# A change to a kernel

A Trainium2 kernel in raw Bass. Each change is traced through the code before it is run; then its result is given, and at the end why.

## The inputs

From the reference program:

~~~python
kernel_name = 'mk_seq_postln_d1_jaxref_r8_343fdb'
_drawn_inputs = setup_inputs
def setup_inputs(seed: int=0):
    np.random.seed(seed)
    _w = jnp.asarray
    def _L0_attn_setup():
        import jax, jax.numpy as jnp
        import numpy as np
        NUM_HEADS = 16
        HIDDEN = 128
        HEAD_DIM = HIDDEN // NUM_HEADS
        B, L = (2, 256)
        key = jax.random.key(seed)
        ks = jax.random.split(key, 5)
        scale = 1.0 / np.sqrt(HIDDEN)
        return {'x': jax.random.normal(ks[0], (B, L, HIDDEN), dtype=jnp.float32), 'Wq': jax.random.normal(ks[1], (HIDDEN, HIDDEN), dtype=jnp.float32) * scale, 'Wk': jax.random.normal(ks[2], (HIDDEN, HIDDEN), dtype=jnp.float32) * scale, 'Wv': jax.random.normal(ks[3], (HIDDEN, HIDDEN), dtype=jnp.float32) * scale, 'Wo': jax.random.normal(ks[4], (HIDDEN, HIDDEN), dtype=jnp.float32) * scale}
    _L0_attn_in = _L0_attn_setup()
    def _L0_ffn_setup():
        import jax, jax.numpy as jnp
        import numpy as np
        B, L, D = (2, 128, 128)
        HID, E, K = (256, 8, 2)
        key = jax.random.key(seed)
        ks = jax.random.split(key, 4)
        std = 0.02
        return {'x': jax.random.normal(ks[0], (B, L, D), dtype=jnp.float32), 'router_scale': jnp.ones((D,), dtype=jnp.float32), 'router_w': jax.random.normal(ks[1], (D, E), dtype=jnp.float32) * std, 'gating_w': jax.random.normal(ks[2], (E, 2, HID, D), dtype=jnp.float32) * std, 'linear_w': jax.random.normal(ks[3], (E, HID, D), dtype=jnp.float32) * std, 'per_expert_scale': jnp.ones((E,), dtype=jnp.float32)}
    _L0_ffn_in = _L0_ffn_setup()
    _d = {'L0_attn_x': _L0_attn_in['x'], 'L0_attn_Wq': _L0_attn_in['Wq'], 'L0_attn_Wk': _L0_attn_in['Wk'], 'L0_attn_Wv': _L0_attn_in['Wv'], 'L0_attn_Wo': _L0_attn_in['Wo'], 'L0_ffn_router_scale': _L0_ffn_in['router_scale'], 'L0_ffn_router_w': _L0_ffn_in['router_w'], 'L0_ffn_gating_w': _L0_ffn_in['gating_w'], 'L0_ffn_linear_w': _L0_ffn_in['linear_w'], 'L0_ffn_per_expert_scale': _L0_ffn_in['per_expert_scale']}
    _x0 = _d['L0_attn_x']
    _d['L0_attn_x'] = jax.random.normal(jax.random.fold_in(jax.random.key(seed), 1), (1, 2048, 128), dtype=_x0.dtype)
    del _x0
    return _d
def setup_inputs(seed=0):
    import zlib
    import numpy as np
    out = dict(_drawn_inputs(seed))
    spreads = {'L0_ffn_router_scale': (1.0, 0.6), 'L0_ffn_per_expert_scale': (1.0, 0.6)}
    factors = {'L0_attn_Wq': 3.459,
     'L0_ffn_router_w': 8.0,
     'L0_ffn_gating_w': 8.0,
     'L0_ffn_linear_w': 8.0}
    for name, (base, spread) in spreads.items():
        noise = np.random.default_rng([zlib.crc32(name.encode()), seed]).standard_normal(out[name].shape)
        drawn = base * np.exp(spread * noise) if base else spread * noise
        out[name] = jnp.asarray(drawn.astype(out[name].dtype))
    for name, factor in factors.items():
        out[name] = (out[name] * factor).astype(out[name].dtype)
    return out
~~~

## The kernel

This version passes the check below. Parts that the changes do not touch are left out, as marked.

~~~python
from contextlib import ExitStack
import concourse.bass as bass
from concourse import mybir
from concourse.alu_op_type import AluOpType as ALU
F32 = mybir.dt.float32
F32R = mybir.dt.float32r
I32 = mybir.dt.int32
U32 = mybir.dt.uint32
ACT = mybir.ActivationFunctionType
AX = mybir.AxisListType
P = 128
D = 128
T = 2048
CHUNKS = T // P
GROUP = 4
GROUPS = CHUNKS // GROUP
PAIR = 2
PAIRS = CHUNKS // PAIR
H, HD = 16, 8
HE = HD + 1
KV = H * HE * HD
HEADS = [(0, 6), (6, 12), (12, 16)]
E, K, HID = 8, 2, 256
HB = HID // P
REGION = T + P
SPARE = E * REGION
BUFS = 8
FULL = T * K // P
TILES = FULL + E - 1
ROUNDS, REST = divmod(TILES, BUFS)
NSPARE = TILES - FULL
PADS = E + NSPARE
ROW = D + 2
LN_EPS, RMS_EPS, DEN_MIN = 1e-5, 1e-6, 1e-6
BELOW = -3.0e38
CONST = {}
# ... lines 37 to 41 left out
NCONST = _at
class Steps:
    def __init__(self, eng, sem):
        self.eng, self.sem, self.base, self.n = eng, sem, 0, 0
    def start(self, base):
        self.base, self.n = base, 0
    def ready(self, last=0):
        self.eng.wait_ge(self.sem, self.base + self.n - last)
    def did(self, ins):
        ins.then_inc(self.sem, 1)
        self.n += 1
    def chain(self, ins):
        self.did(ins)
        self.ready()
def build(nc, xT, x, wqkv, wo, rw, rscale, pes, gate_w, lin_w, consts, out):
    zbuf = nc.dram_tensor("zbuf", (SPARE + NSPARE * P, ROW), F32, kind="Internal").ap()
    both = nc.dram_tensor("both", (K * T + PADS * P, D), F32, kind="Internal").ap()
    with ExitStack() as ctx:
        def sb(name, shape, dt=F32):
            return ctx.enter_context(nc.sbuf_tensor(name, shape, dt))
        def bank(name, shape):
            return ctx.enter_context(nc.psum_tensor(name, shape, F32))
        def sem(name):
            return ctx.enter_context(nc.semaphore(name))
        C = sb("C", [P, NCONST])
        def const(name):
            a, b = CONST[name]
            return C[:, a:b]
# ... lines 70 to 73 left out
        w_r = sb("w_r", [P, E])
# ... lines 75 to 95 left out
        pads = sb("pads", [P, PADS, ROW])
        zero = sb("zero", [P, H * HE])
        y = sb("y", [P, GROUP + 1, D])
        zs = sb("zs", [P, GROUP, D])
        junk = sb("junk", [P, 2, D])
        rows = sb("rows", [P, GROUP, K, ROW])
        zT = sb("zT", [P, GROUP, P])
        lgs = sb("lgs", [P, GROUP, E])
        ysum = sb("ysum", [P, GROUP])
        negm = sb("negm", [P, GROUP])
        ssq = sb("ssq", [P, GROUP])
        vare = sb("vare", [P, GROUP])
        rstd = sb("rstd", [P, GROUP])
# ... lines 109 to 114 left out
        R = {n: sb("r_" + n, [P, GROUP, E]) for n in names}
# ... lines 116 to 119 left out
        comb12 = sb("comb12", [P, K, GROUP, E])
        tok = sb("tok", [P, K * GROUP])
        rank = sb("rank", [P, 2, GROUP, E])
        base = sb("base", [P, GROUP + 1, E])
        pos12 = sb("pos12", [P, K, GROUP, E])
        slot_f = sb("slot_f", [P, K * GROUP])
        slot = sb("slot", [P, K * GROUP], I32)
        cnt_i = sb("cnt_i", [P, E], I32)
        nt_f = sb("nt_f", [P, E])
        nt_i = sb("nt_i", [P, E], I32)
        nt_s = sb("nt_s", [P, E], I32)
        ntile = sb("ntile", [P, E])
        cumA = sb("cumA", [P, E])
        cumB = sb("cumB", [P, E])
# ... lines 134 to 159 left out
        B = [bank(f"bank{i}", [P, 512]) for i in range(8)]
        qkv_ps = B[0]
        pre_ps = B[2:5]
        state_ps = B[5][:, 0:H * HE]
        turn_ps = B[1]
        qT_ps, oT_ps = B[1][:, 0:P], B[1][:, P:2 * P]
        inter_ps, rank_ps = B[6][:, 0:H * HE], B[6][:, 256:256 + 2 * GROUP * E]
        y_ps, lg_ps = B[7][:, 0:D], B[7][:, 256:256 + GROUP * E]
# ... lines 168 to 179 left out
        act_in = sem("act_in")
# ... lines 181 to 203 left out
        z_done = sem("z_done")
        zsq_done = sem("zsq_done")
        v_z_done = sem("v_z_done")
        v_zsq_done = sem("v_zsq_done")
        zTp_done = sem("zTp_done")
        zT_done = sem("zT_done")
        lg_done = sem("lg_done")
# ... lines 211 to 219 left out
        rows_done = sem("rows_done")
        route_done = sem("route_done")
        scattered = sem("scattered")
# ... lines 223 to 249 left out
        res_done = sem("res_done")
        res2_done = sem("res2_done")
        stored = sem("stored")
        pads_done = sem("pads_done")
        scatter_go = sem("scatter_go")
        dve_steps = sem("dve_steps")
        def exists(g, m):
            return not isinstance(g, int) or 0 <= GROUP * g + m < CHUNKS
        def groups(eng, step, start=lambda g: None):
            for m in range(-2, 2):
                step(0, m, None)
            for m in range(2, 6):
                step(0, m, None)
            with eng.Fori(1, GROUPS - 1) as g:
                start(g)
                for m in range(2, 6):
                    step(g, m, m - 2)
            start(GROUPS - 1)
            for m in range(2, 6):
                step(GROUPS - 1, m, m - 2)
        def at(k):
            return slice(k, k + 1) if isinstance(k, int) else bass.ds(k, 1)
        def after(eng, signal, count):
            if not (isinstance(count, int) and count <= 0):
                eng.wait_ge(signal, count)
        def tiles(eng, *stages):
            def step(k, n, rounds=0):
                for lag, stage in stages:
                    if not isinstance(k, int) or 0 <= k - lag < TILES:
                        stage(k - lag, (n - lag) % BUFS, rounds + (n - lag) // BUFS)
            for k in range(REST):
                step(k, k)
            with eng.Fori(0, ROUNDS) as i:
                for b in range(BUFS):
                    step(BUFS * i + (REST + b), REST + b, i)
            for k in range(TILES, TILES + max(lag for lag, _ in stages)):
                step(k, k)
        block = ctx.enter_context(nc.Block())
        @block.sync
        def _(sp):
# ... lines 290 to 293 left out
                    sp.dma_start(C[:, :], consts).then_inc(c_loaded, 16)
            sp.dma_start(w_o[:, :], wo).then_inc(wr_loaded, 16)
            sp.dma_start(w_rs[:, :], rscale).then_inc(z_saved, 16)
            sp.dma_start(pes_b[:, :], pes).then_inc(wr_loaded, 16)
            sp.dma_start(xs[:, :, :], x.rearrange("(c p) d -> p c d", p=P)).then_inc(x_loaded, 16)
            def save_z(g):
                if isinstance(g, int) and g == GROUPS - 1:
                    sp.wait_ge(z_done, GROUP * g + GROUP // 2)
                    sp.wait_ge(v_z_done, GROUP // 2)
                else:
                    sp.wait_ge(z_done, GROUP * g + GROUP)
                sp.dma_start(zall[:, bass.ds(GROUP * g, GROUP), :], zs[:, :, :]).then_inc(z_saved, 16)
            def load(g):
                for j in range(GROUP):
                    n = GROUP * g + j
                    sp.wait_ge(qkv_done, n - GROUP + 1)
                    sp.dma_start(xTs[:, j, :], xT[:, bass.ds(n * P, P)]).then_inc(xT_loaded[j], 16)
                if not isinstance(g, int):
                    save_z(g - 2)
# ... lines 313 to 325 left out
            for e in range(E):
                sp.reg_load(end, cnt_i[0:1, e:e + 1])
                at = sp.snap(end, min_val=0, max_val=SPARE - P)
                sp.dma_start(zbuf[bass.ds(at, P), :], pads[:, e, :]).then_inc(padded, 16)
            sp.dma_start(zbuf[SPARE:, :].rearrange("(b p) r -> p b r", p=P), pads[:, E:, :]).then_inc(padded, 16)
            sp.wait_ge(table_done, 1)
            first_rows = []
# ... lines 333 to 336 left out
            sp.wait_ge(padded, 16 * (E + 1))
            sp.wait_ge(scattered, 16 * (K * CHUNKS + 1))
            for b in range(BUFS):
                sp.dma_start(zin[:, b, :], zbuf[bass.ds(first_rows[b], P), :]).then_inc(zin_loaded[b], 16)
# ... lines 341 to 347 left out
            for k in range(BUFS * ROUNDS, TILES):
# ... lines 349 to 351 left out
                sp.wait_ge(placed[b], 16 * ROUNDS)
                sp.dma_start(zin[:, b, :], zbuf[bass.ds(at_row, P), :]).then_inc(zin_loaded[b], 16)
            for b in range(BUFS):
                sp.wait_ge(placed[b], 16 * (ROUNDS + (b < REST)))
# ... lines 356 to 367 left out
        def _(pool):
            pool.dma_start(w_r0[:, :], rw).then_inc(scattered, 16)
            pool.memset(v1[:, :, :], 1.0).then_inc(pool_set_up, 1)
            pool.memset(pads[:, :, :], 0.0).then_inc(pool_set_up, 1)
            pool.wait_ge(c_loaded, 16)
            pool.wait_ge(pool_set_up, 2)
            pool.tensor_copy(pads[:, :, D + 1].bitcast(I32), const("pad"))\
                .then_inc(pads_done, 1)
            def outer(g, m):
                n, s = GROUP * g + m, m % GROUP
                pool.wait_ge(phi_done, n + 1)
                after(pool, pre_done, 3 * (n - GROUP + 1))
                a = v1[:, s, :].rearrange("p (h e) -> p h e", e=HE).unsqueeze(3).to_broadcast([P, H, HE, HD])
                b = qk[:, s, D:2 * D].rearrange("p (h d) -> p h d", d=HD).unsqueeze(2).to_broadcast([P, H, HE, HD])
                pool.tensor_tensor(kv[:, s, :].rearrange("p (h e d) -> p h e d", e=HE, d=HD), a, b,
                                   ALU.mult).then_inc(kv_done, 1)
            def norm_pow(g):
                pool.wait_ge(vare_done, g + 1)
                pool.tensor_tensor(rstd[:, :], vare[:, :], const("half"), ALU.pow).then_inc(rstd_done, 1)
            def rms_pow(g):
                pool.wait_ge(zsqe_done, g + 1)
                pool.tensor_tensor(rrms[:, :], zsqe[:, :], const("half"), ALU.pow).then_inc(rrms_done, 1)
            def scatter(g, part=range(GROUP)):
                pool.wait_ge(route_done, g + 1)
                pool.wait_ge(rows_done, GROUP * g + GROUP)
                for j in part:
                    for r in range(K):
                        c = r * GROUP + j
                        pool.indirect_dma_start(
                            zbuf, bass.IndirectOffsetOnAxis(ap=slot[:, c:c + 1].bitcast(U32), axis=0),
                            rows[:, j, r, :], None).then_inc(scattered, 16)
            def step(g, m, route):
                if route == 0:
                    if g >= 2:
                        scatter(g - 2, (0,))
                    norm_pow(g - 1)
                if route == 2:
                    rms_pow(g - 1)
                if exists(g, m + 2):
                    outer(g, m + 2)
                if route == 0 and g >= 2:
                    scatter(g - 2, (1,))
                if route == 2 and g >= 2:
                    scatter(g - 2, (2, 3))
            for m in range(-2, 2):
                step(0, m, None)
            for g in range(GROUPS):
                for m in range(2, 6):
                    step(g, m, m - 2 if g else None)
            last = GROUPS - 1
            norm_pow(last)
            scatter(last - 1, (0, 1))
            rms_pow(last)
            scatter(last - 1, (2, 3))
            scatter(last)
            def place(k, b):
                pool.wait_ge(yout_done, k + 1)
                pool.sem_inc(scatter_go, 1)
                pool.indirect_dma_start(
                    both, bass.IndirectOffsetOnAxis(ap=zin[:, b, D + 1:D + 2].bitcast(U32), axis=0),
                    yout[:, b, :], None).then_inc(placed[b], 16)
            with pool.Fori(0, ROUNDS) as i:
                for b in range(BUFS):
# ... lines 431 to 433 left out
            def power(g):
                c = slice(PAIR * g, PAIR * g + PAIR)
                pool.wait_ge(fvar_done, g + 1)
                pool.tensor_tensor(frs[:, c], fvar[:, c], const("half")[:, 0:PAIR], ALU.pow).then_inc(frs_done, 1)
            for g in range(PAIRS):
                c = slice(PAIR * g, PAIR * g + PAIR)
                if g % 2:
                    pool.wait_ge(pl_loaded[g], 16)
                    pool.tensor_tensor(s1[:, c, :], pl[:, c, 0, :], pl[:, c, 1, :], ALU.add).then_inc(s1_done, 1)
                if g >= 2:
                    power(g - 2)
# ... lines 445 to 447 left out
        def _(pe):
            def project(g, m):
                n = GROUP * g + m
                pe.wait_ge(xT_loaded[m % GROUP], 16 * (g + m // GROUP + 1))
                after(pe, act_in, 3 * n)
                pe.matmul(qkv_ps[:, 0:3 * D], xTs[:, m % GROUP, :], w_qkv[:, :], start=True, stop=True)\
                  .then_inc(qkv_done, 1)
            def prefix(g, m):
                n, s = GROUP * g + m, m % GROUP
                pe.wait_ge(phi_done, n + 1)
                after(pe, oT_done, n - 1)
                pe.transpose(qT_ps, qk[:, s, 0:D], const("ident")).then_inc(qTp_done, 1)
                pe.wait_ge(kv_done, n + 1)
                for b, (h0, h1) in enumerate(HEADS):
                    after(pe, pre_used, 3 * (n - 1) + b + 1 if not isinstance(g, int) or n else 0)
                    c0, c1 = h0 * HE * HD, h1 * HE * HD
                    pe.matmul(pre_ps[b][:, 0:c1 - c0], const("tri"), kv[:, s, c0:c1], start=True, stop=True)\
                      .then_inc(pre_done, 1)
            def state(g, m):
                n, s = GROUP * g + m, m % GROUP
                pe.wait_ge(state_used, n + 1)
                pe.matmul(state_ps, qk[:, s, D:2 * D], v1[:, s, :], start=False, stop=False,
                          skip_group_check=True).then_inc(state_done, 1)
                pe.wait_ge(qT_done, n + 1)
                after(pe, inter_used, n)
                pe.matmul(inter_ps, qT[:, m % 2, :], state_m[:, m % 2, :], start=True, stop=True)\
                  .then_inc(inter_done, 1)
            def turn_o(g, m):
                n = GROUP * g + m
                pe.wait_ge(o_done, n + 1)
                pe.wait_ge(qT_done, n + 2 if exists(g, m + 1) else CHUNKS)
                pe.transpose(oT_ps, o[:, m % 2, :], const("ident")).then_inc(oTp_done, 1)
            def put_out(g, m):
                n = GROUP * g + m
                pe.wait_ge(oT_done, n + 1)
                after(pe, y_used, n)
                pe.matmul(y_ps, oT[:, m % 2, :], w_o[:, :], start=True, stop=False)
                pe.matmul(y_ps, const("ident"), xs[:, at(n), :].rearrange("p c d -> p (c d)"), start=False, stop=True).then_inc(y_done, 1)
            def turn_z(g):
                last = isinstance(g, int) and g == GROUPS - 1
                pe.wait_ge(z_done, GROUP * g + (GROUP // 2 if last else GROUP))
                for i in range(GROUP):
                    if last and i == GROUP // 2:
                        pe.wait_ge(v_z_done, GROUP // 2)
                    t = pe.transpose(turn_ps[:, i * P:(i + 1) * P], zs[:, i, :], const("ident"))
                t.then_inc(zTp_done, 1)
            def logits(g):
                pe.wait_ge(zT_done, g + 1)
                for i in range(GROUP):
                    t = pe.matmul(lg_ps[:, E * i:E * i + E], zT[:, i, :], w_r[:, :], start=True, stop=True)
                t.then_inc(lg_done, 1)
            def ranks(g):
                pe.wait_ge(ind_done, g + 1)
                flat = R["ind"][:, :, :].rearrange("p c e -> p (c e)")
                n = GROUP * E
                pe.matmul(rank_ps[:, 0:n], const("stri"), flat, start=True, stop=True).then_inc(rank_done, 1)
                pe.matmul(rank_ps[:, n:2 * n], const("ones"), flat, start=True, stop=True).then_inc(rank_done, 1)
            def clear_state():
                pe.wait_ge(c_loaded, 16)
                pe.wait_ge(set_up, 1)
                pe.matmul(state_ps, zero[:, 0:P], zero[:, :], start=True, stop=False, skip_group_check=True)\
                  .then_inc(state_zero, 1)
            pe.wait_ge(w_loaded, 16)
            def step(g, m, route):
                if route == 2:
                    if exists(g, m - 1):
                        prefix(g, m - 1)
                    if exists(g, m + 2):
                        project(g, m + 2)
                    pe.wait_ge(qT_done, GROUP * g + m if exists(g, m - 1) else CHUNKS)
                    turn_z(g - 1)
                    if exists(g, m - 1):
                        state(g, m - 1)
                    pe.wait_ge(y_used, GROUP * g + m - 2 if exists(g, m - 3) else CHUNKS)
                    logits(g - 1)
                    if exists(g, m - 2):
                        turn_o(g, m - 2)
                        pe.wait_ge(lgs_done, g)
                        put_out(g, m - 2)
                    return
                first = isinstance(g, int) and g == 0 and m == 1
                if exists(g, m + 2) and not first:
                    project(g, m + 2)
                if isinstance(g, int) and g == 0 and m == -1:
                    clear_state()
                if exists(g, m - 1):
                    prefix(g, m - 1)
                if first:
                    project(g, m + 2)
                if exists(g, m - 2):
                    turn_o(g, m - 2)
                if route == 3 and exists(g, m - 1):
                    pe.wait_ge(inter_used, GROUP * g + m - 1)
                    ranks(g - 1)
                    pe.wait_ge(rank_used, g)
                if exists(g, m - 1):
                    state(g, m - 1)
                if exists(g, m - 2):
                    if isinstance(g, int) and g == 0 and m == 2:
                        pe.wait_ge(set_up, 3)
                        pe.wait_ge(wr_loaded, 32)
                        pe.wait_ge(x_loaded, 16)
                    put_out(g, m - 2)
                if route == 3 and not exists(g, m - 1):
                    ranks(g - 1)
            groups(pe, step)
            last = GROUPS - 1
            turn_z(last)
            logits(last)
            ranks(last)
            expert = [pe.alloc_register(f"expert{b}") for b in range(4)]
            def look_up(k, b):
                pe.reg_load(expert[b % 4], tile_e[0:1, at(k)])
            def expert_of(b):
                return pe.snap(expert[b % 4], min_val=0, max_val=E - 1)
            def turn_in(k, b, rnd):
                pe.wait_ge(zin_loaded[b], 16 * (rnd + 1))
                pe.transpose(zinT_ps[b % 2][:, 0:P], zin[:, b, 0:D], const("ident")).then_inc(zinTp_done, 1)
            def gates(k, b, rnd):
                e = expert_of(b)
                hi, lo = w_hi[:, bass.ds(e, 1), :], w_lo[:, bass.ds(e, 1), :]
                hi, lo = (w.rearrange("p e h -> p (e h)") for w in (hi, lo))
                pe.wait_ge(zin_lo_done, k + 1)
                g = gate_ps[b % 2][:, :]
                pe.matmul(g, zin_hi[:, b % 2, :], hi, start=True, stop=False)
                pe.matmul(g, zin_hi[:, b % 2, :], lo, start=False, stop=False)
                pe.matmul(g, zin_lo[:, b % 2, :], hi, start=False, stop=True).then_inc(gate_done, 1)
                if not isinstance(k, int) or k + 1 < TILES:
                    look_up(k + 1, b + 1)
            def output(k, b, rnd):
                e = expert_of(b)
                pe.wait_ge(actT_done, k + 1)
                for h in range(HB):
                    mm = pe.matmul(yout_ps[b % 2][:, 0:D], actT[:, b % 2, h, :],
                                   w_l[:, bass.ds(e * (HB * D) + h * D, D)], start=(h == 0), stop=(h == HB - 1))
                mm.then_inc(yp_done, 1)
            def turn_act(k, b, rnd):
                pe.wait_ge(act_done, k + 1)
                for h in range(HB):
                    mm = pe.transpose(actT_ps[b % 2][:, h * P:(h + 1) * P], act[:, b % 2, h * P:(h + 1) * P],
                                      const("ident"))
                mm.then_inc(actTp_done, 1)
            pe.wait_ge(w_lo_done, E)
            pe.wait_ge(wl_loaded, 16)
            pe.wait_ge(table_done, 1)
            pe.wait_ge(route_done, GROUPS)
            look_up(0, 0)
            tiles(pe, (0, turn_in), (1, gates), (3, output), (2, turn_act))
        @block.scalar
        def _(ac):
            def inputs(g, m):
                n = GROUP * g + m
                ac.wait_ge(qkv_done, n + 1)
                after(ac, phi_done, n - 1)
                ac.activation(eqk[:, m % 2, :], qkv_ps[:, 0:2 * D], ACT.Exp).then_inc(act_in, 1)
                ac.activation(rqk[:, m % 2, :], qkv_ps[:, 0:2 * D], ACT.Relu).then_inc(act_in, 1)
                after(ac, state_done, n - GROUP + 1)
                after(ac, kv_done, n - GROUP + 1)
                ac.activation(v1[:, m % GROUP, :].rearrange("p (h e) -> p h e", e=HE)[:, :, 0:HD],
                              qkv_ps[:, 2 * D:3 * D].rearrange("p (h d) -> p h d", d=HD),
                              ACT.Copy).then_inc(act_in, 1)
            def copy_qT(g, m):
                n = GROUP * g + m
                ac.wait_ge(qTp_done, n + 1)
                after(ac, inter_done, n - 1)
                ac.copy(qT[:, m % 2, :], qT_ps).then_inc(qT_done, 1)
            def copy_oT(g, m):
                n = GROUP * g + m
                ac.wait_ge(oTp_done, n + 1)
                after(ac, y_done, n - 1)
                ac.copy(oT[:, m % 2, :], oT_ps).then_inc(oT_done, 1)
            def copy_y(g, m, aside):
                n, s = GROUP * g + m, m % GROUP
                ac.wait_ge(y_done, n + 1)
                after(ac, negm_done, g + m // GROUP)
                ac.activation(y[:, GROUP if aside else s, :], y_ps, ACT.Identity, accum_out=ysum[:, s:s + 1]).then_inc(y_used, 1)
            def spread(g):
                ac.wait_ge(negm_done, g + 1)
                after(ac, y_moved, g)
                for i in range(GROUP):
                    after(ac, ssq_done, GROUP * g + i)
                    ac.activation(junk[:, 0, :], y[:, i, :], ACT.Square, bias=negm[:, i:i + 1],
                                  accum_out=ssq[:, i:i + 1]).then_inc(ssq_done, 1)
            def normalise(g, chunks=range(GROUP)):
                ac.wait_ge(shift_done, g + 1)
                ac.wait_ge(rstd_done, g + 1)
                after(ac, rows_done, GROUP * g)
                ac.wait_ge(z_saved, 16 * (g + 1))
                for i in chunks:
                    ac.activation(zs[:, i, :], y[:, i, :], ACT.Identity, bias=shift[:, i:i + 1],
                                  scale=rstd[:, i:i + 1]).then_inc(z_done, 1)
            def move_y(g):
                ac.wait_ge(z_done, GROUP * g + GROUP)
                ac.wait_ge(y_used, GROUP * g + GROUP + 1)
                ac.copy(y[:, 0, :], y[:, GROUP, :]).then_inc(y_moved, 1)
            def squares(g, chunks=range(GROUP)):
                for i in chunks:
                    ac.wait_ge(z_done, GROUP * g + i + 1)
                    after(ac, zsq_done, GROUP * g + i)
                    ac.activation(junk[:, 1, :], zs[:, i, :], ACT.Square,
                                  accum_out=zsq[:, i:i + 1]).then_inc(zsq_done, 1)
            def copy_zT(g):
                ac.wait_ge(zTp_done, g + 1)
                ac.copy(zT[:, :, :].rearrange("p c t -> p (c t)"), turn_ps[:, :]).then_inc(zT_done, 1)
            def copy_logits(g):
                ac.wait_ge(lg_done, g + 1)
                ac.copy(lgs[:, :, :].rearrange("p c e -> p (c e)"), lg_ps).then_inc(lgs_done, 1)
            def fill_rows(g):
                if isinstance(g, int) and g == GROUPS - 1:
                    ac.wait_ge(v_z_done, GROUP // 2)
                ac.wait_ge(scattered, 16 * (K * GROUP * g + 1))
                for i in range(GROUP):
                    ac.activation(rows[:, i, :, 0:D], zs[:, i, :].unsqueeze(1).to_broadcast([P, K, D]),
                                  ACT.Copy).then_inc(rows_done, 1)
            def exp_logits(g):
                ac.wait_ge(dlog_done, g + 1)
                ac.activation(R["elog"][:, :, :], R["dlog"][:, :, :], ACT.Exp).then_inc(elog_done, 1)
            def split_weights(i):
                ac.wait_ge(wg_loaded[i], 16)
                for e in range(i * E // GROUP, (i + 1) * E // GROUP):
                    ac.copy(w_hi[:, e, :], w_g[:, e, :]).then_inc(w_hi_done, 1)
            ac.preload_act_table_set("exp_and_others")
            ac.wait_ge(pool_set_up, 1)
            def step(g, m, route):
                if route == 1:
                    if exists(g, m - 1):
                        copy_qT(g, m - 1)
                    if exists(g, m - 2):
                        copy_oT(g, m - 2)
                    normalise(g - 1)
                    if exists(g, m - 3):
                        move_y(g - 1)
                    if exists(g, m + 2):
                        inputs(g, m + 2)
                elif route == 2:
                    if exists(g, m - 1):
                        copy_qT(g, m - 1)
                    squares(g - 1)
                    copy_zT(g - 1)
                    if exists(g, m + 2):
                        inputs(g, m + 2)
                    copy_logits(g - 1)
                    if exists(g, m - 2):
                        copy_oT(g, m - 2)
                else:
                    if exists(g, m + 2):
                        inputs(g, m + 2)
                    if exists(g, m - 1):
                        copy_qT(g, m - 1)
                    if exists(g, m - 2):
                        copy_oT(g, m - 2)
                if route == 0:
                    spread(g - 1)
                if exists(g, m - 2):
                    copy_y(g, m - 2, route == 0)
                if route == 2:
                    exp_logits(g - 1)
                if route == 3:
                    if not exists(g, m - 1):
                        spread(g)
                    fill_rows(g - 1)
                if isinstance(g, int) and g == 0 and m >= 2:
                    split_weights(m - 2)
            groups(ac, step)
            last = GROUPS - 1
            ahead = range(GROUP // 2)
            normalise(last, ahead)
            squares(last, ahead)
            copy_zT(last)
            copy_logits(last)
            exp_logits(last)
            ac.preload_act_table_set("gelu_apprx_tanh_and_others")
            fill_rows(last)
            def split_zin(k, b, rnd):
                ac.wait_ge(zinTp_done, k + 1)
                ac.copy(zin_hi[:, b % 2, :], zinT_ps[b % 2][:, 0:P]).then_inc(zin_hi_done, 1)
            def gelu_gate(k, b, rnd):
                ac.wait_ge(gate_done, k + 1)
                ac.activation(gelu[:, b % 2, :], gate_ps[b % 2][:, 0:HID], ACT.Gelu_apprx_tanh).then_inc(gelu_done, 1)
            def copy_actT(k, b, rnd):
                ac.wait_ge(actTp_done, k + 1)
                ac.copy(actT[:, b % 2, :, :].rearrange("p h t -> p (h t)"), actT_ps[b % 2][:, 0:HID])\
                  .then_inc(actT_done, 1)
            tiles(ac, (0, split_zin), (1, gelu_gate), (2, copy_actT))
            def spread2(g):
                ac.wait_ge(fneg_done, g + 1)
                for i in range(PAIR * g, PAIR * g + PAIR):
                    if i:
                        ac.wait_ge(fssq_done, i)
                    ac.activation(junk[:, 0, :], s2[:, i, :], ACT.Square, bias=fneg[:, i:i + 1],
                                  accum_out=fssq[:, i:i + 1]).then_inc(fssq_done, 1)
            def scale2(g):
                i = PAIR * g + 1
                ac.wait_ge(fshift_done, g + 1)
                ac.wait_ge(frs_done, g + 1)
                ac.activation(res[:, i, :], s2[:, i, :], ACT.Identity, bias=fshift[:, i:i + 1],
                              scale=frs[:, i:i + 1]).then_inc(res2_done, 1)
# ... lines 745 to 751 left out
        def _(ve):
# ... lines 753 to 762 left out
            def heads(t, n=H):
                return t.rearrange("p (h e) -> p h e", e=HE)
            def features(g, m):
                n, s = GROUP * g + m, m % GROUP
                ve.wait_ge(act_in, 3 * (n + 1))
                after(ve, state_done, n - GROUP + 1)
                after(ve, kv_done, n - GROUP + 1)
                ve.scalar_tensor_tensor(out=qk[:, s, :], in0=eqk[:, m % 2, :], scalar=1.0, in1=rqk[:, m % 2, :],
                                        op0=ALU.min, op1=ALU.add).then_inc(phi_done, 1)
            def mask_state(g, m):
                n = GROUP * g + m
                if isinstance(g, int) and n < 1:
                    ve.wait_ge(state_zero, 1)
                else:
                    ve.wait_ge(state_done, n)
                after(ve, inter_done, n - 1)
                ve.tensor_tensor(state_m[:, m % 2, :], state_ps, const("block"), ALU.mult).then_inc(state_used, 1)
# ... lines 780 to 819 left out
            def by_token(t):
                return t.unsqueeze(2).to_broadcast([P, GROUP, E])
            def by_rank(t):
                return t.unsqueeze(1).to_broadcast([P, K, GROUP, E])
            def tt(out, a, b, op, last=0):
                st.ready(last)
                st.did(ve.tensor_tensor(out, a, b, op))
            def ts(out, a, s1, s2, op0, op1=None, last=0):
                st.ready(last)
                st.did(ve.tensor_scalar(out, a, s1, s2, op0) if op1 is None else
                       ve.tensor_scalar(out, a, s1, s2, op0, op1))
            def reduce(out, a, op, last=0):
                st.ready(last)
                st.did(ve.tensor_reduce(out, a, AX.X, op))
            def inverse(out, a, last=0):
                st.ready(last)
                st.did(ve.reciprocal(out, a))
            def copy(out, a, last=0):
                st.ready(last)
                st.did(ve.tensor_copy(out, a))
            desc = const("desc").rearrange("p (c e) -> p c e", e=E)
            A = {n: t[:, :, :] for n, t in R.items()} | {n: t[:, :] for n, t in R1.items()}
            rank_of, tot_of = rank[:, 0], rank[:, 1]
            def mean_and_variance(g, i):
                if i == 1:
                    ve.wait_ge(y_used, GROUP * g + GROUP)
                    ve.tensor_scalar(negm[:, :], ysum[:, :], -1.0 / D, None, ALU.mult).then_inc(negm_done, 1)
                if i == 4:
                    ve.wait_ge(ssq_done, GROUP * g + GROUP)
                    ve.tensor_scalar(vare[:, :], ssq[:, :], 1.0 / D, LN_EPS, ALU.mult, ALU.add)\
                      .then_inc(vare_done, 1)
                if i == 8:
                    ve.wait_ge(rstd_done, g + 1)
                    ve.wait_ge(negm_done, g + 1)
                    ve.tensor_tensor(shift[:, :], negm[:, :], rstd[:, :], ALU.mult).then_inc(shift_done, 1)
            def choose(g, i):
                if i == 1:
                    if isinstance(g, int) and g == GROUPS - 1:
                        ve.wait_ge(zsq_done, GROUP * g + GROUP // 2)
                        ve.wait_ge(v_zsq_done, GROUP // 2)
                    else:
                        ve.wait_ge(zsq_done, GROUP * g + GROUP)
                    ve.tensor_scalar(zsqe[:, :], zsq[:, :], D * RMS_EPS, None, ALU.add).then_inc(zsqe_done, 1)
                if i == 3:
                    ve.wait_ge(lgs_done, g + 1)
                    ve.wait_ge(rrms_done, g + 1)
                    tt(A["logit"], lgs[:, :, :], by_token(rrms[:, :]), ALU.mult)
                if i == 4:
                    reduce(A["m1"], A["logit"], ALU.max)
                    tt(A["eq1"], A["logit"], by_token(A["m1"]), ALU.is_equal)
                if i == 5:
                    tt(A["key1"], A["eq1"], desc, ALU.mult)
                    reduce(A["k1"], A["key1"], ALU.max)
                if i == 6:
                    tt(A["ind1"], desc, by_token(A["k1"]), ALU.is_equal)
                    ve.tensor_tensor(A["dlog"], A["logit"], by_token(A["m1"]), ALU.subtract).then_inc(dlog_done, 1)
                    st.ready()
                    st.did(ve.scalar_tensor_tensor(out=A["rest"], in0=A["ind1"], scalar=BELOW, in1=A["logit"],
                                                   op0=ALU.mult, op1=ALU.add))
                if i == 7:
                    reduce(A["m2"], A["rest"], ALU.max)
                    tt(A["eq2"], A["rest"], by_token(A["m2"]), ALU.is_equal)
                if i == 8:
                    tt(A["key2"], A["eq2"], desc, ALU.mult)
                    reduce(A["k2"], A["key2"], ALU.max)
                    tt(A["ind2"], desc, by_token(A["k2"]), ALU.is_equal)
                    st.ready()
                    ve.tensor_tensor(A["ind"], A["ind1"], A["ind2"], ALU.add).then_inc(ind_done, 1)
            def weigh_and_place(g, i):
                if i == 0:
# ... lines 890 to 914 left out
                    tt(A["combs"], A["comb"], pes_b[:, :].unsqueeze(1).to_broadcast([P, GROUP, E]), ALU.mult, last=1)
                    tt(base[:, 4, :], tot_of[:, 3, :], base[:, 3, :], ALU.add, last=1)
                if i == 7:
                    tt(comb12[:, :, :, :], by_rank(A["combs"]), ind12[:, :, :, :], ALU.mult, last=1)
                    tt(A["pos"], rank_of, base[:, 0:GROUP, :], ALU.add, last=1)
                if i == 8:
                    ve.wait_ge(scattered, 16 * (K * GROUP * g + 1))
                    reduce(rows[:, :, :, D].rearrange("p c r -> p r c"), comb12[:, :, :, :], ALU.add, last=1)
                    tt(pos12[:, :, :, :], by_rank(A["pos"]), ind12[:, :, :, :], ALU.mult, last=1)
                    copy(rows[:, :, :, D + 1].bitcast(I32).rearrange("p c r -> p r c"),
                         tok[:, :].rearrange("p (r c) -> p r c", c=GROUP), last=1)
                    reduce(slot_f[:, :].rearrange("p (r c) -> p r c", c=GROUP), pos12[:, :, :, :], ALU.add, last=1)
                    ts(tok[:, :], tok[:, :], float(K * GROUP * P), None, ALU.add, last=1)
                    copy(slot[:, :], slot_f[:, :], last=1)
                    st.ready()
                    ve.tensor_copy(base[:, 0, :], base[:, GROUP, :]).then_inc(route_done, 1)
            parts = (mean_and_variance, lambda g, i: None, choose, weigh_and_place)
            def step(g, m, route):
                def between(i):
                    if route is not None:
                        parts[route](g - 1, i)
                if route == 0 and (not isinstance(g, int) or g > 1):
                    ve.wait_ge(route_done, g - 1)
                if exists(g, m - 1):
                    attend(g, m - 1, between)
                else:
                    if exists(g, m + 2):
                        features(g, m + 2)
                    if isinstance(g, int) and g == 0 and m == 0:
                        mask_state(0, 0)
                    for i in range(9):
                        if route == 3 and i in (2, 8):
                            mean_and_variance(g, i // 2)
                        between(i)
            ROUTE_STEPS = 12 + 21
# ... lines 950 to 952 left out
            st.start(lead + ROUTE_STEPS * last)
            ve.wait_ge(route_done, last)
            mean_and_variance(last, 8)
            behind = range(GROUP // 2, GROUP)
            ve.wait_ge(shift_done, GROUPS)
            ve.wait_ge(rows_done, GROUP * last)
            ve.wait_ge(z_saved, 16 * (last + 1))
            for i in behind:
                ve.tensor_scalar(zs[:, i, :], y[:, i, :], rstd[:, i:i + 1], shift[:, i:i + 1], ALU.mult,
                                 ALU.add).then_inc(v_z_done, 1)
            for i in behind:
                ve.wait_ge(v_z_done, i - GROUP // 2 + 1)
                if i > GROUP // 2:
                    ve.wait_ge(v_zsq_done, i - GROUP // 2)
                ve.scalar_tensor_tensor(out=junk[:, 0, :], in0=zs[:, i, :], scalar=1.0, in1=zs[:, i, :],
                                        op0=ALU.mult, op1=ALU.mult,
                                        accum_out=zsq[:, i:i + 1]).then_inc(v_zsq_done, 1)
            for part in parts[1:]:
                for i in range(9):
                    part(last, i)
            ve.wait_ge(route_done, GROUPS)
            assert st.n == ROUTE_STEPS, st.n
            ve.tensor_copy(cnt_i[:, :], base[:, 0, :]).then_inc(cnt_done, 1)
            st.chain(ve.scalar_tensor_tensor(out=nt_f[:, :], in0=base[:, 0, :], scalar=float(P - 1),
                                             in1=const("ebase"), op0=ALU.add, op1=ALU.subtract))
            st.chain(ve.tensor_copy(nt_i[:, :], nt_f[:, :]))
            st.chain(ve.tensor_scalar(nt_s[:, :], nt_i[:, :], P.bit_length() - 1, None, ALU.arith_shift_right))
# ... lines 980 to 1005 left out
            def rest_zin(k, b, rnd):
                ve.wait_ge(zin_hi_done, k + 1)
                ve.tensor_tensor(zin_lo[:, b % 2, :], zinT_ps[b % 2][:, 0:P], zin_hi[:, b % 2, :].bitcast(F32),
                                 ALU.subtract).then_inc(zin_lo_done, 1)
            def activate(k, b, rnd):
                ve.wait_ge(gelu_done, k + 1)
                ve.scalar_tensor_tensor(out=act[:, b % 2, :], in0=gelu[:, b % 2, :], scalar=zin[:, b, D:D + 1],
                                        in1=gate_ps[b % 2][:, HID:2 * HID], op0=ALU.mult, op1=ALU.mult)\
                  .then_inc(act_done, 1)
            def take(k, b, rnd):
                ve.wait_ge(yp_done, k + 1)
                ve.tensor_copy(yout[:, b, :], yout_ps[b % 2][:, 0:D]).then_inc(yout_done, 1)
            tiles(ve, (0, rest_zin), (3, take), (1, activate))
            ve.wait_ge(z_saved, 16 * (GROUPS + 1))
            def total(g):
                c = slice(PAIR * g, PAIR * g + PAIR)
                if g % 2:
                    ve.wait_ge(s1_done, g // 2 + 1)
                else:
                    ve.wait_ge(pl_loaded[g], 16)
                    ve.tensor_tensor(s1[:, c, :], pl[:, c, 0, :], pl[:, c, 1, :], ALU.add).then_inc(s1v_done, 1)
                    ve.wait_ge(s1v_done, g // 2 + 1)
                for i in range(PAIR * g, PAIR * g + PAIR):
                    ve.scalar_tensor_tensor(out=s2[:, i, :], in0=s1[:, i, :], scalar=1.0, in1=zall[:, i, :],
                                            op0=ALU.mult, op1=ALU.add,
                                            accum_out=fsum[:, i:i + 1]).then_inc(fsum_done, 1)
            def means(g):
                c = slice(PAIR * g, PAIR * g + PAIR)
                ve.wait_ge(fsum_done, PAIR * (g + 1))
                ve.tensor_scalar(fneg[:, c], fsum[:, c], -1.0 / D, None, ALU.mult).then_inc(fneg_done, 1)
            def variances(g):
                c = slice(PAIR * g, PAIR * g + PAIR)
                ve.wait_ge(fssq_done, PAIR * (g + 1))
                ve.tensor_scalar(fvar[:, c], fssq[:, c], 1.0 / D, LN_EPS, ALU.mult, ALU.add).then_inc(fvar_done, 1)
            def scale(g):
                i = PAIR * g
                ve.wait_ge(frs_done, g + 1)
                ve.wait_ge(fneg_done, g + 1)
                ve.tensor_tensor(fshift[:, i + 1:i + 2], fneg[:, i + 1:i + 2], frs[:, i + 1:i + 2],
                                 ALU.mult).then_inc(fshift_done, 1)
                ve.tensor_scalar(res[:, i, :], s2[:, i, :], fneg[:, i:i + 1], frs[:, i:i + 1], ALU.add,
                                 ALU.mult).then_inc(res_done, 1)
# ... lines 1048 to 1057 left out
def constants():
# ... lines 1059 to 1061 left out
    def put(name, v):
        a, b = CONST[name]
        c[:, a:b] = v
# ... lines 1065 to 1069 left out
    put("desc", np.tile(E - np.arange(E), GROUP)[None, :])
# ... lines 1071 to 1076 left out
def kernel(**inputs):
# ... lines 1078 to 1097 left out
    args = [nc.dram_tensor("in_" + k, v.shape, F32, kind="ExternalInput").ap() for k, v in arrays.items()]
    out = nc.dram_tensor("out_0", (T, D), F32, kind="ExternalOutput").ap()
# ... lines 1100 to 1103 left out
~~~

## The check

Each version is built for the chip and then run in the instruction-level simulator with its race detector on. The run must end, and the outputs must be finite and agree with the reference within bounds. A version can fail by a data race, a semaphore race, a deadlock, NaN or inf, wrong values, a read of memory that it has not written, or a refusal by the build. The simulator fills memory that was never written with NaN and refuses most reads of bytes that still belong to an earlier tile.

## Change 1, to the kernel above

~~~diff
--- before.py
+++ after.py
@@ -99,6 +99,7 @@
         zs = sb("zs", [P, GROUP, D])
         junk = sb("junk", [P, 2, D])
         rows = sb("rows", [P, GROUP, K, ROW])
+        last_rows = sb("last_rows", [P, GROUP, K, ROW])
         zT = sb("zT", [P, GROUP, P])
         lgs = sb("lgs", [P, GROUP, E])
         ysum = sb("ysum", [P, GROUP])
@@ -253,6 +254,10 @@
         pads_done = sem("pads_done")
         scatter_go = sem("scatter_go")
         dve_steps = sem("dve_steps")
+        def is_last(g):
+            return isinstance(g, int) and g == GROUPS - 1
+        def rows_of(g):
+            return last_rows if is_last(g) else rows
         def exists(g, m):
             return not isinstance(g, int) or 0 <= GROUP * g + m < CHUNKS
         def groups(eng, step, start=lambda g: None):
@@ -297,7 +302,7 @@
             sp.dma_start(pes_b[:, :], pes).then_inc(wr_loaded, 16)
             sp.dma_start(xs[:, :, :], x.rearrange("(c p) d -> p c d", p=P)).then_inc(x_loaded, 16)
             def save_z(g):
-                if isinstance(g, int) and g == GROUPS - 1:
+                if is_last(g):
                     sp.wait_ge(z_done, GROUP * g + GROUP // 2)
                     sp.wait_ge(v_z_done, GROUP // 2)
                 else:
@@ -389,13 +394,13 @@
                 pool.tensor_tensor(rrms[:, :], zsqe[:, :], const("half"), ALU.pow).then_inc(rrms_done, 1)
             def scatter(g, part=range(GROUP)):
                 pool.wait_ge(route_done, g + 1)
-                pool.wait_ge(rows_done, GROUP * g + GROUP)
                 for j in part:
+                    pool.wait_ge(rows_done, GROUP * g + j + 1)
                     for r in range(K):
                         c = r * GROUP + j
                         pool.indirect_dma_start(
                             zbuf, bass.IndirectOffsetOnAxis(ap=slot[:, c:c + 1].bitcast(U32), axis=0),
-                            rows[:, j, r, :], None).then_inc(scattered, 16)
+                            rows_of(g)[:, j, r, :], None).then_inc(scattered, 16)
             def step(g, m, route):
                 if route == 0:
                     if g >= 2:
@@ -416,9 +421,9 @@
                     step(g, m, m - 2 if g else None)
             last = GROUPS - 1
             norm_pow(last)
-            scatter(last - 1, (0, 1))
+            scatter(last - 1, (0,))
             rms_pow(last)
-            scatter(last - 1, (2, 3))
+            scatter(last - 1, (1, 2, 3))
             scatter(last)
             def place(k, b):
                 pool.wait_ge(yout_done, k + 1)
@@ -484,16 +489,29 @@
                 pe.matmul(y_ps, oT[:, m % 2, :], w_o[:, :], start=True, stop=False)
                 pe.matmul(y_ps, const("ident"), xs[:, at(n), :].rearrange("p c d -> p (c d)"), start=False, stop=True).then_inc(y_done, 1)
             def turn_z(g):
-                last = isinstance(g, int) and g == GROUPS - 1
-                pe.wait_ge(z_done, GROUP * g + (GROUP // 2 if last else GROUP))
+                pe.wait_ge(z_done, GROUP * g + GROUP)
                 for i in range(GROUP):
-                    if last and i == GROUP // 2:
-                        pe.wait_ge(v_z_done, GROUP // 2)
                     t = pe.transpose(turn_ps[:, i * P:(i + 1) * P], zs[:, i, :], const("ident"))
                 t.then_inc(zTp_done, 1)
             def logits(g):
                 pe.wait_ge(zT_done, g + 1)
                 for i in range(GROUP):
+                    t = pe.matmul(lg_ps[:, E * i:E * i + E], zT[:, i, :], w_r[:, :], start=True, stop=True)
+                t.then_inc(lg_done, 1)
+            def turn_last_z():
+                pe.wait_ge(z_done, CHUNKS - GROUP // 2)
+                for i in range(GROUP // 2):
+                    t = pe.transpose(turn_ps[:, i * P:(i + 1) * P], zs[:, i, :], const("ident"))
+                t.then_inc(zTp_done, 1)
+                pe.wait_ge(v_z_done, GROUP // 2)
+                pe.wait_ge(act_in, 3 * CHUNKS)
+                for i in range(GROUP // 2, GROUP):
+                    t = pe.transpose(qkv_ps[:, i * P:(i + 1) * P], zs[:, i, :], const("ident"))
+                t.then_inc(zTp_done, 1)
+            def last_logits():
+                for i in range(GROUP):
+                    if i % (GROUP // 2) == 0:
+                        pe.wait_ge(zT_done, GROUPS + i // (GROUP // 2))
                     t = pe.matmul(lg_ps[:, E * i:E * i + E], zT[:, i, :], w_r[:, :], start=True, stop=True)
                 t.then_inc(lg_done, 1)
             def ranks(g):
@@ -552,8 +570,8 @@
                     ranks(g - 1)
             groups(pe, step)
             last = GROUPS - 1
-            turn_z(last)
-            logits(last)
+            turn_last_z()
+            last_logits()
             ranks(last)
             expert = [pe.alloc_register(f"expert{b}") for b in range(4)]
             def look_up(k, b):
@@ -649,15 +667,22 @@
             def copy_zT(g):
                 ac.wait_ge(zTp_done, g + 1)
                 ac.copy(zT[:, :, :].rearrange("p c t -> p (c t)"), turn_ps[:, :]).then_inc(zT_done, 1)
+            def copy_last_zT():
+                for half, turned in enumerate((turn_ps, qkv_ps)):
+                    chunks = slice(half * GROUP // 2, (half + 1) * GROUP // 2)
+                    ac.wait_ge(zTp_done, GROUPS + half)
+                    ac.copy(zT[:, chunks, :].rearrange("p c t -> p (c t)"),
+                            turned[:, chunks.start * P:chunks.stop * P]).then_inc(zT_done, 1)
             def copy_logits(g):
                 ac.wait_ge(lg_done, g + 1)
                 ac.copy(lgs[:, :, :].rearrange("p c e -> p (c e)"), lg_ps).then_inc(lgs_done, 1)
             def fill_rows(g):
-                if isinstance(g, int) and g == GROUPS - 1:
+                if is_last(g):
                     ac.wait_ge(v_z_done, GROUP // 2)
-                ac.wait_ge(scattered, 16 * (K * GROUP * g + 1))
+                else:
+                    ac.wait_ge(scattered, 16 * (K * GROUP * g + 1))
                 for i in range(GROUP):
-                    ac.activation(rows[:, i, :, 0:D], zs[:, i, :].unsqueeze(1).to_broadcast([P, K, D]),
+                    ac.activation(rows_of(g)[:, i, :, 0:D], zs[:, i, :].unsqueeze(1).to_broadcast([P, K, D]),
                                   ACT.Copy).then_inc(rows_done, 1)
             def exp_logits(g):
                 ac.wait_ge(dlog_done, g + 1)
@@ -713,7 +738,7 @@
             ahead = range(GROUP // 2)
             normalise(last, ahead)
             squares(last, ahead)
-            copy_zT(last)
+            copy_last_zT()
             copy_logits(last)
             exp_logits(last)
             ac.preload_act_table_set("gelu_apprx_tanh_and_others")
@@ -854,7 +879,7 @@
                     ve.tensor_tensor(shift[:, :], negm[:, :], rstd[:, :], ALU.mult).then_inc(shift_done, 1)
             def choose(g, i):
                 if i == 1:
-                    if isinstance(g, int) and g == GROUPS - 1:
+                    if is_last(g):
                         ve.wait_ge(zsq_done, GROUP * g + GROUP // 2)
                         ve.wait_ge(v_zsq_done, GROUP // 2)
                     else:
@@ -918,16 +943,18 @@
                     tt(comb12[:, :, :, :], by_rank(A["combs"]), ind12[:, :, :, :], ALU.mult, last=1)
                     tt(A["pos"], rank_of, base[:, 0:GROUP, :], ALU.add, last=1)
                 if i == 8:
-                    ve.wait_ge(scattered, 16 * (K * GROUP * g + 1))
-                    reduce(rows[:, :, :, D].rearrange("p c r -> p r c"), comb12[:, :, :, :], ALU.add, last=1)
+                    to = rows_of(g)
+                    if not is_last(g):
+                        ve.wait_ge(scattered, 16 * (K * GROUP * g + 1))
+                    reduce(to[:, :, :, D].rearrange("p c r -> p r c"), comb12[:, :, :, :], ALU.add, last=1)
                     tt(pos12[:, :, :, :], by_rank(A["pos"]), ind12[:, :, :, :], ALU.mult, last=1)
-                    copy(rows[:, :, :, D + 1].bitcast(I32).rearrange("p c r -> p r c"),
+                    copy(to[:, :, :, D + 1].bitcast(I32).rearrange("p c r -> p r c"),
                          tok[:, :].rearrange("p (r c) -> p r c", c=GROUP), last=1)
                     reduce(slot_f[:, :].rearrange("p (r c) -> p r c", c=GROUP), pos12[:, :, :, :], ALU.add, last=1)
                     ts(tok[:, :], tok[:, :], float(K * GROUP * P), None, ALU.add, last=1)
-                    copy(slot[:, :], slot_f[:, :], last=1)
-                    st.ready()
-                    ve.tensor_copy(base[:, 0, :], base[:, GROUP, :]).then_inc(route_done, 1)
+                    copy(base[:, 0, :], base[:, GROUP, :], last=1)
+                    st.ready(2)
+                    ve.tensor_copy(slot[:, :], slot_f[:, :]).then_inc(route_done, 1)
             parts = (mean_and_variance, lambda g, i: None, choose, weigh_and_place)
             def step(g, m, route):
                 def between(i):
@@ -970,7 +997,7 @@
             for part in parts[1:]:
                 for i in range(9):
                     part(last, i)
-            ve.wait_ge(route_done, GROUPS)
+            st.ready()
             assert st.n == ROUTE_STEPS, st.n
             ve.tensor_copy(cnt_i[:, :], base[:, 0, :]).then_inc(cnt_done, 1)
             st.chain(ve.scalar_tensor_tensor(out=nt_f[:, :], in0=base[:, 0, :], scalar=float(P - 1),
~~~

### Trace

1. The hunks in order.
- `last_rows` is a new SBUF buffer [P, 4, 2, 130] fp32, 4160 bytes per partition.
- `is_last` and `rows_of` are helpers; `rows_of(3)` is `last_rows`.
- `save_z` has its test renamed.
- `scatter` waits `rows_done` per chunk j and reads `rows_of(g)`.
- The Pool tail splits `scatter(last - 1)` as (0,), then `rms_pow(last)`, then (1, 2, 3).
- `turn_z` loses its last-group branch. `turn_last_z` turns chunks 0, 1 into `turn_ps` (bank 1) and chunks 2, 3 into `qkv_ps` (bank 0). `last_logits` waits `zT_done` twice.
- `copy_last_zT` makes two copies, each raising `zT_done`.
- `fill_rows` writes `rows_of(g)` and skips the `scattered` wait for the last group.
- `weigh_and_place` at i == 8 skips the `scattered` wait for the last group, writes `rows_of(g)`, and swaps the order of the `base` and `slot` copies.
- The tail's `ve.wait_ge(route_done, GROUPS)` becomes `st.ready()`.

2. Constants: CHUNKS = 16, GROUP = 4, GROUPS = 4, last = 3. Is the symbolic g of a loop ever taken for the last group? `groups` runs `Fori(1, GROUPS - 1)`, so g is 1 and 2, and routing handles g - 1. Group 3's routing is called after `groups` with the int 3, and Pool uses a Python range. `is_last` selects exactly group 3 on ACT, DVE and Pool.

3. `last_rows`: who writes what Pool sends? ACT `fill_rows(3)` writes columns 0:D, with `rows_done` going from 13 to 16. DVE writes columns D and D + 1 at i == 8. `scatter(3)` waits `route_done` >= 4 and, for j, `rows_done` >= 13 + j. All 130 columns of each row are written under that name first. The whole-buffer growth is about 4 KiB; the total cannot be formed from the printed lines.

4. Per-chunk wait in `scatter`: for g = 0, j = 0 it waits `rows_done` >= 1, for j = 3 it waits 4. ACT fills i in order, so chunk j is present. For g = 2 the last wait is 12. No count is missed.

5. PE: does `turn_last_z` meet the right values? Groups 0 to 2 raise `zTp_done` to 3. The first half raises it to 4 and the second to 5; `copy_last_zT` waits 4, then 5. `zT_done` goes 3, 4, 5, and `last_logits` waits 4 at i = 0 and 5 at i = 2. `z_done` >= 14 is met by 12 plus the two of `normalise(last, ahead)`. No cycle: the second half needs `v_z_done` >= 2 from DVE and `act_in` >= 48, both independent of the first half's copy.

6. Banks: PE writes bank 0 columns 256:512 while ACT may read bank 1, so the two differ. Earlier readers of bank 0 are ACT's three `inputs` instructions per chunk, 48 in all, and `pe.wait_ge(act_in, 3 * CHUNKS)` covers them. The second half writes bank 0 while nothing else reads it, because ACT's read waits for `zTp_done` >= 5. Each transpose is 128 columns, so it stays within the 512-column bank. Fine.

7. The order swap on DVE. `reduce(slot_f)`, `ts(tok)` and `copy(base)` each count once; `st.ready(2)` then waits for all but the last two, which includes the `slot_f` reduce and the `rows` index copy before it. The count is unchanged: the `slot` copy leaves the steps and the `base` copy joins, so the assertion on `ROUTE_STEPS` still holds. The tail's `st.ready()` waits for the `base` copy before `cnt_i` reads `base`. Fine for these reads.

8. What did the dropped DVE wait guard? The old line was `ve.wait_ge(scattered, 16 * (K * GROUP * g + 1))`; for g = 3 that is 16 * 25 = 400, meaning `w_r0`'s load and all 24 scatters of groups 0, 1 and 2 have landed. It stood ahead of the writes to `rows`, and also ahead of the write to `slot`. `rows` has been given a second buffer. `slot` has not: `slot = sb("slot", [P, K * GROUP], I32)` is one buffer, and each `indirect_dma_start` in `scatter` takes its offsets from `slot[:, c:c + 1]` whatever the group.

9. Is the group-3 write of `slot` ordered after the group-2 reads by some other path? Pool's tail runs `norm_pow(3)`, `scatter(2, (0,))`, `rms_pow(3)`, `scatter(2, (1, 2, 3))`, `scatter(3)`. The latest Pool signal that DVE needs in group 3 is `rrms_done` >= 4, in `choose` at i == 3. That is raised by `rms_pow(3)`, which sits before the six indirect DMAs of chunks 1, 2 and 3. Those six have c = 1, 5, 2, 6, 3, 7.

10. Other paths into DVE: `zsq_done`, `rows_done` (>= 12, from `fill_rows(2)`, which waited `scattered` >= 272 only), `lgs_done`, `dlog`/`elog_done` and `rank_done` come from ACT and PE, and `z_saved` from SP's DMAs. ACT's `fill_rows(3)` no longer waits `scattered`, and it comes after `exp_logits` anyway. PE's `turn_last_z`, `last_logits` and `ranks(3)` wait nothing raised by a scatter. Lines 890 to 914 of `weigh_and_place` are left out; the printed ones hold a `scattered` wait only under `if not is_last(g)`. So nothing printed orders `ve.tensor_copy(slot[:, :], slot_f[:, :])` of group 3 against Pool's six reads.

11. Does issue order help even for chunk 0? Its two DMAs are issued before `rms_pow(3)`, yet the Trainium skill's DMA page says the ordering a kernel author has is the completion semaphore, and no wait on `scattered` remains here. Chunks 1 to 3 are worse: they are not even issued before `rrms_done`. If the write came first, rows of group 2 would go to group 3's slots, but the unordered access itself comes ahead of that.

12. Remaining places. `fill_rows(3)` without its wait writes only `last_rows`, which no earlier DMA reads, so that removal closes. `tok` is read by the index copy before `ts` on the same in-order count. Groups 0 to 2 keep their `scattered` waits, so `slot` is guarded there: for g = 2, 16 * 17 covers groups 0 and 1.

13. Ranking: the `slot` overwrite in group 3 is an unordered write against indirect DMA offset reads of group 2, present on every schedule because no semaphore path joins them. Wrong scatter destinations could follow only if timing were unlucky. Waits and counts elsewhere close, so the forecast is a data race on `slot`; a wait on `scattered` in the unseen lines would be the only escape.

Verdict before the run: it fails with a data race (chance of passing: 6 in 100).

### Result

The version failed with a data race.

~~~text
RaceCondition: Single-core race (core 0)
WRITE(slot) without proper synchronization with prior op READ(slot) that updates scattered to 288, but this WRITE only waited on scattered >= 272.
Prior Instruction I-638 :  PL DMACopy out=[dt.float32@zbuf_set:[[130, 18304], [1, 130]]] in=[dt.float32@rows_set:[[1040, 128], [1, 130]], dt.uint32@slot_set:[[8, 128], [1, 1]], R[Pool_last_index_636]] queue=qPoolDynamic mode=Copy oob_is_err=True cce_op=AluOpType.bypass single_packet=False ant_dge_precooked=False  update:S[scattered]+=16
Current Instruction I-3195 : DVE TensorCopy wait:S[dve_steps]>=131 out=[dt.int32@slot_set:[[8, 128], [1, 8]]] in=[dt.float32@slot_f_set:[[8, 128], [1, 8]]]  update:S[route_done]++1
~~~

## Trying a fix

Steps 8 to 10 found this. Read I-638, raising `scattered` to 288 = 16 * 18, is group 2's first scatter; write I-3195 is group 3's `slot` copy, whose last `scattered` wait was group 2's 272 = 16 * 17. A second `slot` buffer keeps that wait removed.

~~~diff
--- before.py
+++ after.py
@@ -126,4 +126,5 @@
         slot_f = sb("slot_f", [P, K * GROUP])
         slot = sb("slot", [P, K * GROUP], I32)
+        last_slot = sb("last_slot", [P, K * GROUP], I32)
         cnt_i = sb("cnt_i", [P, E], I32)
         nt_f = sb("nt_f", [P, E])
@@ -259,4 +260,6 @@
         def rows_of(g):
             return last_rows if is_last(g) else rows
+        def slot_of(g):
+            return last_slot if is_last(g) else slot
         def exists(g, m):
             return not isinstance(g, int) or 0 <= GROUP * g + m < CHUNKS
@@ -400,5 +403,5 @@
                         c = r * GROUP + j
                         pool.indirect_dma_start(
-                            zbuf, bass.IndirectOffsetOnAxis(ap=slot[:, c:c + 1].bitcast(U32), axis=0),
+                            zbuf, bass.IndirectOffsetOnAxis(ap=slot_of(g)[:, c:c + 1].bitcast(U32), axis=0),
                             rows_of(g)[:, j, r, :], None).then_inc(scattered, 16)
             def step(g, m, route):
@@ -955,5 +958,5 @@
                     copy(base[:, 0, :], base[:, GROUP, :], last=1)
                     st.ready(2)
-                    ve.tensor_copy(slot[:, :], slot_f[:, :]).then_inc(route_done, 1)
+                    ve.tensor_copy(slot_of(g)[:, :], slot_f[:, :]).then_inc(route_done, 1)
             parts = (mean_and_variance, lambda g, i: None, choose, weigh_and_place)
             def step(g, m, route):
~~~

Group 3 writes `last_slot`, which only `scatter(3)` reads, after `route_done` >= 4 raised by that write. Groups 0 to 2 keep `slot` and its waits. The buffer holds 32 bytes per partition and no count changes. The remaining risk is a later fault: scatters of groups 2 and 3 may now overlap on `zbuf`, though to different rows, as those inside one group already do. Chance of passing: 87 in 100.

The patched version passed the check.

The run confirms that with `last_slot` the conflict on `slot` is gone and no second fault shows; it does not test any hunk of the change alone, and the patched version was not run on a chip. The patch cures the fault and gives up 32 bytes per partition, no overlap. By the printed code, `ve.wait_ge(scattered, 400)` just before group 3's `slot` copy would also serve, but it was not run and would bring back the wait that the change removed.

## Why change 1 failed

The deciding rule is the check's: a compute engine's write to bytes that an earlier DMA reads has to be ordered after that DMA's completion, for example by a wait on its completion count, made by that engine or by another whose later signal reaches it. The Trainium skill's DMA page agrees that the completion semaphore is the ordering available. Before the change, `ve.wait_ge(scattered, 16 * (K * GROUP * g + 1))` at i == 8 protected `rows` and `slot` alike.

On a chip. There is no order there either: if DVE wrote first, rows of group 2 would go to group 3's slots.

The trace in hindsight. Steps 8, 9 and 11 decided it. Step 11 rightly kept chunk 0 in doubt although it is issued earlier, and the message names exactly that chunk's first DMA.

Step 2 is false in "Group 3's routing is called after `groups`": `spread(3)` and `mean_and_variance` at (3, 1) and (3, 4) run inside the last step of `groups`. They take the int 3, so the conclusion about `is_last` stands.

Step 10 rested on the left-out part of `weigh_and_place`; the message settles it, since it shows no later wait on `scattered` there. The same step counts `dlog_done` among the signals from ACT and PE, but DVE raises it itself and ACT waits on it; only `elog_done` comes back from ACT, so no path is added.

To carry over. When a buffer is doubled so that a wait can be dropped, list every write that followed the wait and every operand of the DMAs it counted, offset tables included. Each operand that such a write touches needs its own copy, or the write must be ordered after those DMAs' completion by another path.
